# A change to a kernel

A Trainium2 kernel in raw Bass. Each change is traced through the code before it is run; then its result is given, and at the end why.

## The inputs

From the reference program:

~~~python
kernel_name = 'mk_seq_preln_d1_jaxref_r8_418462'
_drawn_inputs = setup_inputs
def setup_inputs(seed: int=0):
    np.random.seed(seed)
    _w = jnp.asarray
    def _L0_attn_setup():
        import jax, jax.numpy as jnp
        import numpy as np
        key = jax.random.key(seed)
        k1, k2, k3 = jax.random.split(key, 3)
        B, S, D, N = (2, 256, 128, 16)
        H = D // N
        x = jax.random.normal(k1, (B, S, D), dtype=jnp.float32)
        W_qkv = jax.random.normal(k2, (N, D, 3 * H), dtype=jnp.float32) / np.sqrt(D).astype(np.float32)
        W_out = jax.random.normal(k3, (N, H, D), dtype=jnp.float32) / np.sqrt(D).astype(np.float32)
        return {'x': x, 'W_qkv': W_qkv, 'W_out': W_out}
    _L0_attn_in = _L0_attn_setup()
    def _L0_ffn_setup():
        import jax, jax.numpy as jnp
        import numpy as np
        E, K = (8, 2)
        B, S, H, F = (2, 256, 128, 512)
        EPS = 1e-12
        def _expert_ffn(xf, Wi_e, bi_e, Wg_e, bg_e, Wo_e, bo_e, g_e, b_e):
            h = jax.nn.gelu(xf @ Wi_e + bi_e, approximate=False) * jax.nn.sigmoid(xf @ Wg_e + bg_e)
            r = xf + (h @ Wo_e + bo_e)
            mu = jnp.mean(r, axis=-1, keepdims=True)
            var = jnp.mean(jnp.square(r - mu), axis=-1, keepdims=True)
            return (r - mu) * jax.lax.rsqrt(var + EPS) * g_e + b_e
        key = jax.random.key(seed)
        ks = jax.random.split(key, 8)
        s = 0.02
        return {'x': jax.random.normal(ks[0], (B, S, H), jnp.float32), 'Wr': jax.random.normal(ks[1], (H, E), jnp.float32) * s, 'br': jnp.zeros((E,), jnp.float32), 'Wi': jax.random.normal(ks[2], (E, H, F), jnp.float32) * s, 'bi': jnp.zeros((E, F), jnp.float32), 'Wg': jax.random.normal(ks[3], (E, H, F), jnp.float32) * s, 'bg': jnp.zeros((E, F), jnp.float32), 'Wo': jax.random.normal(ks[4], (E, F, H), jnp.float32) * s, 'bo': jnp.zeros((E, H), jnp.float32), 'gamma': jnp.ones((E, H), jnp.float32), 'beta': jnp.zeros((E, H), jnp.float32)}
    _L0_ffn_in = _L0_ffn_setup()
    _d = {'L0_attn_x': _L0_attn_in['x'], 'L0_attn_W_qkv': _L0_attn_in['W_qkv'], 'L0_attn_W_out': _L0_attn_in['W_out'], 'L0_ffn_Wr': _L0_ffn_in['Wr'], 'L0_ffn_br': _L0_ffn_in['br'], 'L0_ffn_Wi': _L0_ffn_in['Wi'], 'L0_ffn_bi': _L0_ffn_in['bi'], 'L0_ffn_Wg': _L0_ffn_in['Wg'], 'L0_ffn_bg': _L0_ffn_in['bg'], 'L0_ffn_Wo': _L0_ffn_in['Wo'], 'L0_ffn_bo': _L0_ffn_in['bo'], 'L0_ffn_gamma': _L0_ffn_in['gamma'], 'L0_ffn_beta': _L0_ffn_in['beta']}
    _x0 = _d['L0_attn_x']
    _d['L0_attn_x'] = jax.random.normal(jax.random.fold_in(jax.random.key(seed), 1), (16, 512, 128), dtype=_x0.dtype)
    del _x0
    return _d
def setup_inputs(seed=0):
    import zlib
    import numpy as np
    out = dict(_drawn_inputs(seed))
    spreads = {'L0_ffn_br': (0.0, 0.1),
     'L0_ffn_bi': (0.0, 0.8),
     'L0_ffn_bg': (0.0, 0.8),
     'L0_ffn_bo': (0.0, 0.34),
     'L0_ffn_gamma': (1.0, 0.2),
     'L0_ffn_beta': (0.0, 0.1)}
    factors = {'L0_ffn_Wi': 5.908, 'L0_ffn_Wg': 8.0, 'L0_ffn_Wo': 5.387}
    for name, (base, spread) in spreads.items():
        noise = np.random.default_rng([zlib.crc32(name.encode()), seed]).standard_normal(out[name].shape)
        drawn = base * np.exp(spread * noise) if base else spread * noise
        out[name] = jnp.asarray(drawn.astype(out[name].dtype))
    for name, factor in factors.items():
        out[name] = (out[name] * factor).astype(out[name].dtype)
    return out
~~~

## The kernel

This version passes the check below. Parts that the changes do not touch are left out, as marked.

~~~python
import concourse.bass as bass
from concourse import mybir
from contextlib import ExitStack
def attention_and_routed_experts(nc, x, w_qkv, w_out, wr, br, wi, bi, wg, bg, wo, bo, gamma, beta, out,
                                 BATCHES=16):
    F32, F32R, BF16, I32 = mybir.dt.float32, mybir.dt.float32r, mybir.dt.bfloat16, mybir.dt.int32
    ALU, ACT, AX = mybir.AluOpType, mybir.ActivationFunctionType, mybir.AxisListType
    B, S, D = x.shape
    NH, _, HD3 = w_qkv.shape
    HD = HD3 // 3
    E, _, F = wi.shape
    P = 128
    NT = S // P
    G = 4
    NG = NH // G
# ... lines 16 to 21 left out
    with ctx:
        part = ctx
        def sb(name, shape, dt=F32):
            return part.enter_context(nc.sbuf_tensor(name, shape, dt))
# ... lines 26 to 29 left out
        x1_d = nc.dram_tensor("x1_scratch", (BATCHES * S, D), F32).ap()
        xn2_d = nc.dram_tensor("xn2_scratch", (BATCHES * S, D), F32).ap()
# ... lines 32 to 47 left out
        logits = sb("logits", [P, BATCHES * NT, E])
# ... lines 49 to 60 left out
        q_stack = sb("q_stack", [P, NG, S], F32R)
        k_stack = sb("k_stack", [P, NG, S], F32R)
# ... lines 63 to 89 left out
        x1_done = sem("x1_done")
# ... lines 91 to 95 left out
        q_stacked = [sem(f"q_stacked{g}") for g in range(NG)]
        k_stacked = [sem(f"k_stacked{g}") for g in range(NG)]
# ... lines 98 to 106 left out
        pv_read = sem("pv_read")
# ... lines 108 to 112 left out
        x1_stored = sem("x1_stored")
        xn2_stored = sem("xn2_stored")
# ... lines 115 to 119 left out
        def use(name, b):
            if isinstance(b, int) and b < 0:
                return HEAD.index(name) + 1
            order = MISC_LAST if isinstance(b, int) and b == BATCHES - 1 else MISC
# ... lines 124 to 139 left out
        def items(phase):
            a, bg_, pvg, _, order = phase
            for kind, k in order:
                if kind == "A" and a is None or kind in ("B", "mT") and bg_ is None \
                        or kind in ("PV", "OT") and pvg is None:
                    continue
                yield kind, k
        def passes(eng, body, n):
            if n > 1:
                with eng.Fori(0, n - 1) as b:
                    body(b, False)
            body(n - 1, True)
        def wait_apart(eng, sem_, value):
            if not isinstance(value, int):
                value = eng.to_reg(value)
                eng.wait_ge(consts, 1)
            eng.wait_ge(sem_, value)
        block = attention.enter_context(nc.Block())
        @block.sync
        def _(sp):
            qkv_v = w_qkv.rearrange("n d h -> d n h")
            for w, c in ((wq, 0), (wk, 1), (wv, 2)):
                sp.dma_start(w[:, :].rearrange("d (n h) -> d n h", h=HD),
                             qkv_v[:, :, c * HD:(c + 1) * HD]).then_inc(w_loaded, 16)
            sp.dma_start(wout[:, :], w_out.rearrange("n h d -> (n h) d")).then_inc(w_loaded, 16)
            sp.dma_start(wr_sb[:, :], wr).then_inc(w_loaded, 16)
            sp.dma_start(br_bc[:, :], br.rearrange("(a e) -> a e", a=1).broadcast_to([P, E])).then_inc(w_loaded, 16)
            def load_x(nb):
                if not (isinstance(nb, int) and nb == 0):
                    wait_apart(sp, ln1_done, nb)
                sp.dma_start(x_in[:, :, :], x[nb, :, :].rearrange("(i p) d -> p i d", p=P)).then_inc(x_loaded, 16)
            def stack(nb, first):
                for g in range(NG):
                    if g == 0:
                        wait_apart(sp, hi_done, 2 * nb + 2)
                        wait_apart(sp, lo_done, 2 * nb + 2)
                    if not first:
                        wait_apart(sp, st_written, (nb - 1) * (NG * NB_) + NB_ * (g + 1))
                        wait_apart(sp, kpad_done, (nb - 1) * NH + G * (g + 1))
                    sp.dma_start(q_stack[MROW:P, g, :].bitcast(F32), zeros[MROW:P, :]).then_inc(q_stacked[g], 16)
                    for c in range(TERMS):
                        rows = slice(32 * c, 32 * c + 32)
                        src = slice(32 * g, 32 * g + 32)
# ... lines 183 to 196 stand in the diff
            sp.wait_ge(consts, 1)
# ... lines 198 to 205 stand in the diff
            def c_(ins):
                nonlocal n
                n += 1
                ins.then_inc(const_a, 1)
                pool.wait_ge(const_a, n)
            c_(pool.memset(ident[:, :], 0.0))
            c_(pool.affine_select(out=ident[:, :], in_=ident[:, :], compare_op=ALU.not_equal, fill=1.0, base=0,
                                  pattern=[[-1, P]], channel_multiplier=1))
            c_(pool.tensor_copy(identb[:, :], ident[:, :]))
            c_(pool.memset(maskneg[:, :], 0.0))
            c_(pool.affine_select(out=maskneg[:, :], in_=maskneg[:, :], compare_op=ALU.is_ge, fill=MASK, base=0,
                                  pattern=[[-1, P]], channel_multiplier=1))
            c_(pool.memset(fold[:, :], 0.0))
            for half in (0, -P // 2):
                c_(pool.affine_select(out=fold[:, :], in_=fold[:, :], compare_op=ALU.not_equal, fill=1.0, base=half,
                                      pattern=[[-1, P // 2]], channel_multiplier=1))
            c_(pool.memset(ones_col[:, :], 1.0))
            c_(pool.memset(rowmask[:, :], 1.0))
            for c in range(TERMS):
                part = rowmask[32 * c:32 * c + 32, :]
                c_(pool.affine_select(out=part, in_=part, compare_op=ALU.is_ge, fill=0.0, base=0,
                                      pattern=[[-HD, G]], channel_multiplier=1))
# ... lines 228 to 241 left out
            def causal_zeros(b, g):
                for j in range(G):
                    wait_apart(pool, exp_done, b * (NG * NB_) + NB_ * g + 3 * (j + 1))
# ... lines 245 to 260 left out
            passes(pool, body, BATCHES)
        @block.tensor
        def _(pe):
# ... lines 264 to 282 left out
            def a_step(nb, g, s):
                i, pair = s // 2, s % 2
                n = nb * (NG * NA) + NA * g + s
# ... lines 286 to 289 left out
                if not (isinstance(nb, int) and nb == 0 and g == 0 and s < 2):
                    pe.wait_ge(sa_read, n - 1)
                width = max(2 * P, P * (i + 1))
                for h in range(2):
                    nc.tensor.matmul(sa[:, s % 2, h, 0:width], q_stack[:, g, i * P:(i + 1) * P],
                                     k_pad[:, G * g + 2 * pair + h, 0:width], start=True, stop=True)
                    last = nc.tensor.matmul(sa[:, s % 2, h, i * P:(i + 1) * P], identb[:, :], maskneg[:, :],
                                            start=False, stop=True, skip_group_check=True)
                last.then_inc(sa_written, 1)
            def b_step(b, g, t):
                j, part = t // 3, t % 3
                n = b * (NG * NB_) + NB_ * g + t
                if t == 0:
                    pe.wait_ge(act_sb, b * NG + g + 1)
                if g > 0 or t >= 2:
                    pe.wait_ge(exp_done, n - 1)
                h = G * g + j
                buf = st[:, t % 2, :]
                if part == 0:
                    mm = [(0, 0, 512)]
                elif part == 1:
                    mm = [(1, 0, 384)]
                else:
                    mm = [(3, 0, 256), (2, 256, 256)]
                for kk, at, w in mm:
                    last = nc.tensor.matmul(buf[:, at:at + w], k_pad[:, h, kk * P:(kk + 1) * P],
                                            q_stack[:, g, S - w:S], start=True, stop=True)
                last.then_inc(st_written, 1)
            def pv_part(b, g, kk):
# ... lines 319 to 326 stand in the diff
                                            probs[:, g % 2, j, PT_OFF[kk]:PT_OFF[kk] + w],
                                            start=(kk == 0), stop=True, skip_group_check=True)
                if kk == NT - 1:
                    last.then_inc(pv_written, 1)
            def body(b, last_pass):
                for phase in phases(last_pass):
                    a, bg_, pvg, with_prep, _ = phase
                    if with_prep:
                        prep(b)
                    for kind, k in items(phase):
                        if kind == "A":
                            a_step(b + 1 if a == 0 else b, a, k)
                        elif kind == "mT":
                            misc_free(f"mT{bg_}", b)
                            pe.wait_ge(sa_read, b * (NG * NA) + NA * (bg_ + 1))
                            for i in range(NT):
                                last = nc.tensor.transpose(misc[0:MROW + G, i * P:(i + 1) * P],
                                                           neg_max[:, bg_ % 2, i, :], ident[:, :])
                            last.then_inc(misc_written, 1)
                        elif kind == "B":
                            b_step(b, bg_, k)
                        elif kind == "PV":
                            pv_part(b, pvg, k)
                        elif kind == "V":
# ... lines 351 to 357 stand in the diff
                            last.then_inc(misc_written, 1)
                        elif kind == "RT":
                            misc_free("RT", b)
                            pe.wait_ge(om_done, (b + 1) * NG)
                            for h in range(HD):
                                last = nc.tensor.matmul(misc[:, h * (P // 2):(h + 1) * (P // 2)],
                                                        o_masked[:, h, :, :, :].rearrange("p n i c -> p (n i c)"),
                                                        fold[:, :], start=True, stop=True)
                            last.then_inc(misc_written, 1)
                        elif kind == "R2":
                            misc_free("R2", b)
                            for i in range(NT):
                                last = nc.tensor.transpose(misc[:, i * P:(i + 1) * P], attn_T[:, i * P:(i + 1) * P],
                                                           ident[:, :])
                            last.then_inc(misc_written, 1)
                        elif kind == "XT":
                            misc_free("XT", b)
                            pe.wait_ge(ln2_done, b + 1)
                            for i in range(NT):
                                last = nc.tensor.transpose(misc[:, i * P:(i + 1) * P], xn2[:, i, :], ident[:, :])
                            last.then_inc(misc_written, 1)
                        elif kind == "LG":
                            misc_free("LG", b)
# ... lines 381 to 390 left out
            passes(pe, body, BATCHES)
        @block.scalar
        def _(act):
            act.wait_ge(consts, 1)
            def copy_misc(name, b, out_, in_, scale=1.0, extra=None):
                act.wait_ge(misc_written, use(name, b))
                ins = nc.scalar.activation(out_, in_, ACT.Copy, scale=scale)
                ins.then_inc(misc_read, 1)
                return ins
            def hi_part(name, b, out_, scale):
                act.wait_ge(misc_written, use(name, b))
                nc.scalar.activation(out_, misc[:, :], ACT.Copy, scale=scale).then_inc(hi_done, 1)
            def prep(b):
                copy_misc("xnT", b, xnT[:, :], misc[:, :])
                for c in range(NG):
                    if not (isinstance(b, int) and b < 0):
                        act.wait_ge(q_stacked[c], 16 * (TERMS + 1) * (b + 1))
                        act.wait_ge(k_stacked[c], 16 * TERMS * (b + 1))
                hi_part("Q", b, q_hi[:, :], SCALE)
                hi_part("K", b, k_hi[:, :], 1.0)
            def values(b):
                act.wait_ge(misc_written, use("V", b))
                if not (isinstance(b, int) and b < 0):
                    act.wait_ge(pv_written, (b + 1) * NG)
                nc.scalar.activation(v_aug[:, :, :, 0:HD],
                                     misc[:, :].rearrange("p (i n h) -> p i n h", i=NT, h=HD),
# ... lines 417 to 422 stand in the diff
                for phase in phases(last_pass):
                    a, bg_, pvg, with_prep, _ = phase
                    if with_prep:
                        prep(b)
                    for kind, k in items(phase):
                        if kind == "mT":
                            act.wait_ge(misc_written, use(f"mT{bg_}", b))
                            nc.scalar.activation(q_stack[MROW:MROW + G, bg_, :], misc[MROW:MROW + G, :],
                                                 ACT.Copy).then_inc(act_sb, 1)
                            act.wait_ge(act_sb, b * NG + bg_ + 1)
                            act.sem_inc(misc_read, 1)
                        elif kind == "B":
                            j, part = k // 3, k % 3
                            n = b * (NG * NB_) + NB_ * bg_ + k + 1
                            act.wait_ge(st_written, n)
                            if k == 0 and bg_ >= 2:
                                act.wait_ge(pv_written, b * NG + bg_ - 1)
                            lo, w, at = ((0, 512, 0), (512, 384, 0), (896, 384, 128))[part]
                            nc.scalar.activation(probs[:, bg_ % 2, j, lo:lo + w], st[:, k % 2, at:at + w],
                                                 ACT.Exp).then_inc(exp_done, 1)
                        elif kind == "PV" and k == NT - 1:
                            act.wait_ge(pv_written, b * NG + pvg + 1)
                            if pvg > 0:
                                act.wait_ge(misc_written, use(f"OT{pvg - 1}", b))
                            nc.scalar.activation(pv_sb[:, :], pv[:, :], ACT.Copy).then_inc(pv_read, 1)
# ... lines 448 to 456 left out
            passes(act, body, BATCHES)
        @block.vector
        def _(dve):
# ... lines 460 to 462 left out
            BEFORE, PER_PASS = 2, 2 + NG + 2
            done = [0]
            def link(ins, b, apart=False):
                done[0] += 1
                ins.then_inc(dve_chain, 1)
                if isinstance(b, int) and b < 0:
# ... lines 469 to 473 left out
            def layernorm(src, dst, st_, mv_, rs_, b, var_done, rstd_done, batch, ready):
# ... lines 475 to 482 left out
                for i in range(NT):
                    last = nc.vector.tensor_scalar(dst[:, i, :], src[:, i, :], mv_[:, i, 0:1], rs_[:, i:i + 1],
                                                   ALU.subtract, ALU.mult)
                last.then_inc(ready, 1)
            def prep(b):
                dve.wait_ge(x_loaded, 16 * (b + 2))
                layernorm(x_in, xn, stats, mv, rstd, b, var1_done, rstd1_done, b + 1, ln1_done)
                for c in range(NG):
                    if not (isinstance(b, int) and b < 0):
                        dve.wait_ge(q_stacked[c], 16 * (TERMS + 1) * (b + 1))
                        dve.wait_ge(k_stacked[c], 16 * TERMS * (b + 1))
                for name, hi, lo, scale, k in (("Q", q_hi, q_lo, SCALE, 1), ("K", k_hi, k_lo, 1.0, 2)):
                    dve.wait_ge(hi_done, 2 * (b + 1) + k)
                    nc.vector.scalar_tensor_tensor(lo[:, :], misc[:, :], scale, hi[:, :].bitcast(F32),
                                                   ALU.mult, ALU.subtract).then_inc(lo_done, 1)
                    dve.wait_ge(lo_done, 2 * (b + 1) + k)
                    dve.sem_inc(misc_read, 1)
            def pad_keys(nb, g, first):
                dve.wait_ge(k_stacked[g], 16 * TERMS * (nb + 1))
                if not first:
                    dve.wait_ge(st_written, (nb - 1) * (NG * NB_) + NB_ * (g + 1))
                for j in range(G):
                    nc.vector.tensor_scalar(k_pad[:, G * g + j, :], k_stack[:, g, :].bitcast(F32), rowmask[:, j:j + 1],
                                       None, ALU.mult).then_inc(kpad_done, 1)
            def reduce_step(nb, g, s):
                i, pair = s // 2, s % 2
                n = nb * (NG * NA) + NA * g + s + 1
# ... lines 510 to 519 left out
            def body(b, last_pass):
                done[0] = 0
                k_ = [0]
                for phase in phases(last_pass):
                    a, bg_, pvg, with_prep, _ = phase
# ... lines 525 to 530 left out
                    if pvg == 3 and not last_pass:
                        pad_keys(b + 1, 1, False)
                    for kind, k in items(phase):
                        if kind == "A":
                            nb = b + 1 if a == 0 else b
                            if k == 0:
                                if a >= 2:
                                    dve.wait_ge(misc_written, use(f"mT{a - 2}", b))
                                elif a == 0:
                                    dve.wait_ge(misc_written, use("mT2", b))
                            reduce_step(nb, a, k)
                        elif kind == "OT":
                            dve.wait_ge(misc_written, use(f"OT{pvg}", b))
                            ot = misc[:, :].rearrange("p (i j c) -> p i j c", i=NT, j=G)
                            link(nc.vector.reciprocal(rden[:, :, :], ot[:, :, :, HD]), b)
                            if pvg == 0 and (not isinstance(b, int) or b > 0):
                                dve.wait_ge(misc_written, use("RT", b - 1))
                            for c in range(2):
                                half = slice(c * (P // 2), (c + 1) * (P // 2))
                                dst = o_masked[half, :, G * pvg:G * pvg + G, :, c].rearrange("p h j i -> p i j h")
                                last = nc.vector.tensor_tensor(
                                    dst, ot[half, :, :, 0:HD],
                                    rden[half, :, :].unsqueeze(3).broadcast_to([P // 2, NT, G, HD]), ALU.mult)
                            last.then_inc(om_done, 1)
                            dve.wait_ge(om_done, b * NG + pvg + 1)
                            dve.sem_inc(misc_read, 1)
                        elif kind == "R2":
# ... lines 558 to 568 stand in the diff
                            dve.wait_ge(misc_written, use("LG", b))
                            nc.vector.tensor_tensor(logits[:, bass.ds(b * NT, NT), :],
                                                    misc[:, 0:NT * E].rearrange("p (i e) -> p i e", i=NT),
                                                    br_bc[:, :].unsqueeze(1).broadcast_to([P, NT, E]),
                                                    ALU.add).then_inc(logits_done, 1)
                            dve.wait_ge(logits_done, b + 1)
                            dve.sem_inc(misc_read, 1)
                assert last_pass or done[0] == PER_PASS, done
            passes(dve, body, BATCHES)
        attention.close()
        part = ctx
        TT = BATCHES * NT
        NTOK = TT * P
        UNROLL = 8
# ... lines 583 to 588 stand in the diff
        wo_sb = sb("wo_sb", [P, E * FC * D])
        stage = sb("stage", [P, 4, F])
        b_all = sb("b_all", [P, F])
        b_rest = sb("b_rest", [P, F])
        b_part = sb("b_part", [P, 3, F], BF16)
        b_stack = sb("b_stack", [P, F], BF16)
        b_sel = sb("b_sel", [P, 2 * E * P], BF16)
        bo_bc = sb("bo_bc", [P, E * D])
        gamma_bc = sb("gamma_bc", [P, E * D])
        beta_bc = sb("beta_bc", [P, E * D])
        upper = sb("upper", [P, P], BF16)
        onesb = sb("onesb", [P, P], BF16)
        iota_e = sb("iota_e", [P, E])
        iota_p = sb("iota_p", [P, P])
        iota_s = sb("iota_s", [P, TILES])
        iota_t = sb("iota_t", [P, TT])
        value = sb("value", [P, TT, 2])
        slot_id = sb("slot_id", [P, TILES])
# ... lines 607 to 614 stand in the diff
        iota_i = sb("iota_i", [P, max(2 * TT, TILES, P)], I32)
        shifted = sb("shifted", [P, TT, E])
        ex = sb("ex", [P, TT, E])
        pr = sb("pr", [P, TT, E])
        pr2 = sb("pr2", [P, TT, E])
        tmp = sb("tmp", [P, TT, E])
        oh = [sb(f"oh{c}", [P, TT, E]) for c in range(2)]
        chosen = sb("chosen", [P, TT, E], BF16)
        mx = sb("mx", [P, TT])
        sm = sb("sm", [P, TT])
        pm = sb("pm", [P, TT, 2])
        first = sb("first", [P, TT])
        tot = sb("tot", [P, E, TT])
        cum = sb("cum", [P, E, TT])
        cmp_ = sb("cmp_", [P, E, TT])
        one_t = sb("one_t", [P, E * TT])
        slot = sb("slot", [P, E, TT])
        count = sb("count", [P, E])
        start = sb("start", [P, E])
        ntile = sb("ntile", [P, E])
        tend = sb("tend", [P, E])
        base = sb("base", [P, E])
        slot2 = sb("slot2", [P, TT, 2])
        slot_i = sb("slot_i", [P, TT, 2], I32)
        part_i = sb("part_i", [P, TT, 2], I32)
        cmp_s = sb("cmp_s", [P, TILES, E])
        exp_f = sb("exp_f", [P, TILES])
        tab_f = sb("tab_f", [P, 3, TILES])
        tab_i = sb("tab_i", [P, TILES], I32)
        counts_ps = pb("counts_ps", [P, 2, TT * E])
        table_ps = pb("table_ps", [P, TILES])
# ... lines 646 to 658 left out
        onehot_done = sem("onehot_done")
        onehot_used = sem("onehot_used")
# ... lines 661 to 664 left out
        def _(sp):
            for k in range(2 * E):
                m, e = k // E, k % E
                if k >= 4:
                    sp.wait_ge(w_lo_done, k - 3)
                sp.dma_start(stage[:, k % 4, :], (wi, wg)[m][e, :, :]).then_inc(stage_loaded[k % 4], 16)
                if k == 3:
                    sp.wait_ge(bias_done, 1)
                    for c in range(3):
                        sp.dma_start(b_all[32 * c:32 * c + E, :], bi).then_inc(bias_loaded, 16)
                        sp.dma_start(b_all[32 * c + E:32 * c + 2 * E, :], bg).then_inc(bias_loaded, 16)
            for e in range(E):
                sp.dma_start(wo_sb[:, e * FC * D:(e + 1) * FC * D].rearrange("p (c d) -> p c d", c=FC),
                             wo[e, :, :].rearrange("(c p) d -> p c d", p=P)).then_inc(ffn_loaded, 16)
            for dst, src in ((bo_bc, bo), (gamma_bc, gamma), (beta_bc, beta)):
                sp.dma_start(dst[:, :], src.rearrange("e d -> (e d)").rearrange("(a n) -> a n", a=1)
                             .broadcast_to([P, E * D])).then_inc(ffn_loaded, 16)
            sp.wait_ge(ffn_loaded, 16 * (E + 3))
        @block.gpsimd
        def _(pool):
# ... lines 685 to 690 left out
            def iota(dst, width, step, base_, mult):
                c_(pool.iota(iota_i[:, 0:width], pattern=[[step, width]], base=base_, channel_multiplier=mult))
# ... lines 693 to 700 left out
            iota(iota_p[:, :], P, 1, 0, 0)
            iota(iota_s[:, :], TILES, 1, 0, 0)
            c_(pool.iota(iota_i[:, 0:2 * TT], pattern=[[2 * P, TT], [1, 2]], base=1, channel_multiplier=2))
            c_(pool.tensor_copy(value[:, :, :].rearrange("p t c -> p (t c)"), iota_i[:, 0:2 * TT]))
            iota(slot_id[:, :], TILES, P, 2 * NTOK + 1, 1)
            c_(pool.memset(b_sel[:, :], 0.0))
            for c in range(3):
                rows = b_sel[32 * c:32 * c + 32, :].rearrange("r (m q) -> r m q", q=P)
                c_(pool.affine_select(out=rows, in_=rows, compare_op=ALU.not_equal, fill=1.0, base=0,
                                      pattern=[[-1, 2 * E], [0, P]], channel_multiplier=1))
            c_(pool.memset(b_stack[:, :], 0.0))
            pool.memset(iota_i[:, 0:1], 0).then_inc(r_ready, 1)
        @block.scalar
        def _(act):
            act.wait_ge(shifted_done, 1)
            nc.scalar.activation(ex[:, :, :], shifted[:, :, :], ACT.Exp).then_inc(exp_ready, 1)
            for k in range(2 * E):
                m, e = k // E, k % E
                act.wait_ge(stage_loaded[k % 4], 16 * (k // 4 + 1))
                nc.scalar.activation(w_hi[m][:, e * F:(e + 1) * F], stage[:, k % 4, :],
                                     ACT.Copy).then_inc(w_hi_done, 1)
        @block.tensor
        def _(pe):
            pe.wait_ge(r_ready, 1)
            pe.wait_ge(chosen_done, 1)
            rhs = chosen[:, :, :].rearrange("p t e -> p (t e)")
# ... lines 727 to 737 stand in the diff
        def _(dve):
            V = nc.vector
            n = 0
            def link(ins):
                nonlocal n
                n += 1
                ins.then_inc(r_chain, 1)
                dve.wait_ge(r_chain, n)
            def low_part(k):
                m, e = k // E, k % E
                dve.wait_ge(w_hi_done, k + 1)
                V.tensor_tensor(w_lo[m][:, e * F:(e + 1) * F], stage[:, k % 4, :],
                                w_hi[m][:, e * F:(e + 1) * F].bitcast(F32), ALU.subtract).then_inc(w_lo_done, 1)
            def over_e(ap):
                return ap.unsqueeze(2).broadcast_to([P, TT, E])
            ie = iota_e[:, :].unsqueeze(1).broadcast_to([P, TT, E])
            V.memset(b_all[:, :], 0.0).then_inc(bias_done, 1)
            link(V.tensor_reduce(mx[:, :], logits[:, :, :], AX.X, ALU.max))
            V.tensor_tensor(shifted[:, :, :], logits[:, :, :], over_e(mx[:, :]), ALU.subtract).then_inc(shifted_done, 1)
            dve.wait_ge(r_ready, 1)
            dve.wait_ge(exp_ready, 1)
            link(V.tensor_reduce(sm[:, :], ex[:, :, :], AX.X, ALU.add))
            link(V.reciprocal(sm[:, :], sm[:, :]))
            link(V.tensor_tensor(pr[:, :, :], ex[:, :, :], over_e(sm[:, :]), ALU.mult))
            src = pr
            for c in range(2):
                link(V.tensor_reduce(pm[:, :, c], src[:, :, :], AX.X, ALU.max))
                link(V.tensor_tensor(tmp[:, :, :], src[:, :, :], over_e(pm[:, :, c]), ALU.is_lt))
                link(V.scalar_tensor_tensor(tmp[:, :, :], tmp[:, :, :], BIG, ie, ALU.mult, ALU.add))
                link(V.tensor_reduce(first[:, :], tmp[:, :, :], AX.X, ALU.min))
                link(V.tensor_tensor(oh[c][:, :, :], ie, over_e(first[:, :]), ALU.is_equal))
                if c == 0:
                    link(V.scalar_tensor_tensor(pr2[:, :, :], oh[0][:, :, :], -2.0, pr[:, :, :], ALU.mult, ALU.add))
# ... lines 771 to 774 left out
            V.tensor_tensor(weight[:, :, :], pm[:, :, :], sm[:, :].unsqueeze(2).broadcast_to([P, TT, 2]), ALU.mult)
# ... lines 776 to 780 left out
            link(V.tensor_tensor_scan(cum[:, :, :].rearrange(flat), one_t[:, :], tot[:, :, :].rearrange(flat), 0.0,
                                      ALU.mult, ALU.add))
# ... lines 783 to 785 left out
            link(V.tensor_tensor(cmp_[:, :, :], count[:, :].unsqueeze(2).broadcast_to([P, E, TT]),
                                 iota_t[:, :].unsqueeze(1).broadcast_to([P, E, TT]), ALU.is_gt))
            link(V.tensor_reduce(ntile[:, :], cmp_[:, :, :], AX.X, ALU.add))
            link(V.tensor_tensor_scan(tend[:, :], one_t[:, 0:E], ntile[:, :], 0.0, ALU.mult, ALU.add))
            link(V.tensor_tensor(base[:, :], tend[:, :], ntile[:, :], ALU.subtract))
            link(V.scalar_tensor_tensor(base[:, :], base[:, :], float(P), start[:, :], ALU.mult, ALU.subtract))
            link(V.tensor_tensor(slot[:, :, :], cum[:, :, :], tot[:, :, :], ALU.subtract))
            link(V.tensor_tensor(slot[:, :, :], slot[:, :, :], base[:, :].unsqueeze(2).broadcast_to([P, E, TT]),
                                 ALU.add))
            link(V.tensor_tensor(slot[:, :, :], slot[:, :, :], within, ALU.add))
            for c in range(2):
                link(V.tensor_tensor(tmp[:, :, :], oh[c][:, :, :], slot[:, :, :].rearrange("p e t -> p t e"), ALU.mult))
                link(V.tensor_reduce(slot2[:, :, c], tmp[:, :, :], AX.X, ALU.add))
            link(V.tensor_copy(slot_i[:, :, :], slot2[:, :, :]))
            link(V.tensor_single_scalar(part_i[:, :, :], slot_i[:, :, :], P - 1, ALU.bitwise_and))
            link(V.tensor_copy(row_f[:, :], part_i[:, :, :].rearrange("p t c -> p (t c)")))
            link(V.tensor_single_scalar(part_i[:, :, :], slot_i[:, :, :], P.bit_length() - 1, ALU.logical_shift_right))
            link(V.tensor_copy(tile_f[:, :], part_i[:, :, :].rearrange("p t c -> p (t c)")))
            link(V.tensor_tensor(cmp_s[:, :, :], iota_s[:, :].unsqueeze(2).broadcast_to([P, TILES, E]),
                                 tend[:, :].unsqueeze(1).broadcast_to([P, TILES, E]), ALU.is_ge))
            link(V.tensor_reduce(exp_f[:, :], cmp_s[:, :, :], AX.X, ALU.add))
            link(V.tensor_scalar(exp_f[:, :], exp_f[:, :], float(E - 1), None, ALU.min))
            link(V.tensor_copy(expert[:, :], exp_f[:, :]))
# ... lines 809 to 822 stand in the diff
            link(V.tensor_copy(b_part[:, 0, :], b_all[:, :]))
            link(V.tensor_tensor(b_rest[:, :], b_all[:, :], b_part[:, 0, :], ALU.subtract))
            link(V.tensor_copy(b_part[:, 1, :], b_rest[:, :]))
            link(V.tensor_tensor(b_all[:, :], b_rest[:, :], b_part[:, 1, :], ALU.subtract))
# ... lines 827 to 833 stand in the diff
            link(V.tensor_scalar(tab_f[:, 0, :], tab_f[:, 0, :], 1.0, None, ALU.subtract))
            link(V.tensor_tensor(tab_f[:, 1, :], tab_f[:, 0, :], tab_f[:, 1, :], ALU.add))
            link(V.tensor_copy(table[:, :, 1], tab_f[:, 1, :]))
            link(V.tensor_scalar(tab_f[:, 2, :], tab_f[:, 0, :], 0.0, None, ALU.max))
            link(V.tensor_copy(tab_i[:, :], tab_f[:, 2, :]))
            V.tensor_single_scalar(table[:, :, 0], tab_i[:, :], 1, ALU.logical_shift_right).then_inc(table_done, 1)
            dve.wait_ge(table_done, 1)
        route.close()
        part = ctx
        NX, NR = 8, 4
        idx = sb("idx", [P, NX, 2], I32)
        xg = sb("xg", [P, NX, D])
        xg_hi = sb("xg_hi", [P, 2, P], F32R)
        xg_lo = sb("xg_lo", [P, 2, P], F32R)
        gelu = sb("gelu", [P, 2, F])
        gate = sb("gate", [P, 2, F])
        hid = sb("hid", [P, 2, F])
        hidT = sb("hidT", [P, 2, F])
        xb = sb("xb", [P, 2, D])
        res = sb("res", [P, NR, D])
        st6 = sb("st6", [P, 2, 6])
        mean_var = sb("mean_var", [P, NR, 2])
        inv_dev = sb("inv_dev", [P, NR])
# ... lines 857 to 877 left out
        def rounds(s, u, n):
            return 16 * (s // n + 1) if isinstance(s, int) else (s - u % n) * (16 // n) + 16
        def stages(eng, stage_fns):
            most = max(lag for lag, _ in stage_fns)
            def step(s, u):
                for lag, fn in stage_fns:
                    if isinstance(s, int) and not 0 <= s - lag < TILES:
# ... lines 885 to 890 left out
            full = TILES // UNROLL - (1 if peel_last else 0)
            if full > 1:
                with eng.Fori(1, full) as k:
                    for u in range(UNROLL):
                        step(k * UNROLL + u, u)
            for s in range(max(full, 1) * UNROLL, TILES + most):
                step(s, s % UNROLL)
        @block.gpsimd
        def _(pool):
            def gather(s, u):
                if not (isinstance(s, int) and s < NX):
                    pool.wait_ge(res_done, s - (NX - 1))
                    pool.wait_ge(scattered[u % NR], rounds(s, u, NR) - 32)
                pool.tensor_copy(idx[:, u, :], table[:, bass.ds(s, 1), :].rearrange("p a c -> p (a c)"))\
                    .then_inc(idx_done, 1)
                wait_apart(pool, idx_done, s + 1)
                pool.indirect_dma_start(xg[:, u, :], None, xn2_d[0:NTOK, :],
                                        bass.IndirectOffsetOnAxis(idx[:, u, 0:1], 0)).then_inc(gathered[u], 16)
# ... lines 909 to 913 left out
            def scatter(s, u):
                wait_apart(pool, z_done, s + 1)
                pool.indirect_dma_start(y2_d, bass.IndirectOffsetOnAxis(idx[:, u, 1:2], 0), z[:, u % NR, :], None)\
                    .then_inc(scattered[u % NR], 16)
            stages(pool, [(3, deviation), (4, scatter), (-3, gather)])
            for r in range(NR):
                pool.wait_ge(scattered[r], 16 * (TILES // NR))
        @block.tensor
        def _(pe):
            def transpose_x(s, u):
                pe.wait_ge(gathered[u], rounds(s, u, NX))
                if not (isinstance(s, int) and s < 1):
                    pe.wait_ge(xlo_done, s)
                nc.tensor.transpose(xt_ps[:, :], xg[:, u, :], ident[:, :]).then_inc(xt_written, 1)
            def up(s, u):
                b2 = u % 2
                e = nc.tensor.value_load(expert[0:1, bass.ds(s, 1)], min_val=0, max_val=E - 1)
                pe.wait_ge(xlo_done, s + 1)
                pe.wait_ge(xhi_done, s + 1)
                if not (isinstance(s, int) and s < 2):
                    pe.wait_ge(gate_done, s - 1)
                for m, dst in ((0, up_i), (1, up_g)):
                    nc.tensor.matmul(dst[:, b2, :], b_sel[:, bass.ds(e * P + m * E * P, P)], b_stack[:, :],
                                     start=True, stop=False)
                    hi = w_hi[m][:, bass.ds(e * F, F)]
                    lo = w_lo[m][:, bass.ds(e * F, F)]
# ... lines 940 to 943 left out
            def down(s, u):
                e = nc.tensor.value_load(expert[0:1, bass.ds(s, 1)], min_val=0, max_val=E - 1)
                pe.wait_ge(hidT_done, s + 1)
                if not (isinstance(s, int) and s < 1):
                    pe.wait_ge(res_done, s)
                for c in range(FC):
                    last = nc.tensor.matmul(y_ps[:, :], hidT[:, u % 2, c * P:(c + 1) * P],
                                            wo_sb[:, bass.ds(e * (FC * D) + c * D, D)],
                                            start=(c == 0), stop=(c == FC - 1))
                last.then_inc(y_written, 1)
            def transpose_h(s, u):
                pe.wait_ge(hid_done, s + 1)
                if not (isinstance(s, int) and s < 1):
# ... lines 957 to 963 left out
        def _(act):
            def activations(s, u):
                act.wait_ge(up_written, s + 1)
                if not (isinstance(s, int) and s < 2):
# ... lines 968 to 971 left out
            def evacuate_h(s, u):
                act.wait_ge(ht_written, s + 1)
                if not (isinstance(s, int) and s < 2):
                    act.wait_ge(y_written, s - 1)
                nc.scalar.activation(hidT[:, u % 2, :], ht_ps[:, :], ACT.Copy, scale=0.5).then_inc(hidT_done, 1)
            def high_x(s, u):
                act.wait_ge(xt_written, s + 1)
                if not (isinstance(s, int) and s < 2):
# ... lines 980 to 983 left out
        def _(dve):
            V = nc.vector
            def product(s, u):
                dve.wait_ge(gelu_done, s + 1)
                dve.wait_ge(gate_done, s + 1)
                if not (isinstance(s, int) and s < 2):
                    dve.wait_ge(ht_written, s - 1)
                V.scalar_tensor_tensor(hid[:, u % 2, :], gate[:, u % 2, :], 1.0, gelu[:, u % 2, :], ALU.add,
                                       ALU.mult).then_inc(hid_done, 1)
            def low_x(s, u):
                dve.wait_ge(xhi_done, s + 1)
                if not (isinstance(s, int) and s < 2):
# ... lines 996 to 998 left out
            def add_bias(s, u):
                e = nc.vector.value_load(expert[0:1, bass.ds(s, 1)], min_val=0, max_val=E - 1)
                dve.wait_ge(gathered[u], rounds(s, u, NX))
                V.tensor_tensor(xb[:, u % 2, :], xg[:, u, :], bo_bc[:, bass.ds(e * D, D)], ALU.add)\
# ... lines 1003 to 1017 left out
            def normalise(s, u):
                r = u % NR
                dve.wait_ge(dev_done, s + 1)
                if not (isinstance(s, int) and s < NR):
                    dve.wait_ge(scattered[r], rounds(s, u, NR) - 16)
                V.tensor_scalar(z[:, r, :], res[:, r, :], mean_var[:, r, 0:1], inv_dev[:, r:r + 1], ALU.subtract,
                                ALU.mult).then_inc(z_chain, 1)
            def scale(s, u):
                e_of[0] = nc.vector.value_load(expert[0:1, bass.ds(s, 1)], min_val=0, max_val=E - 1)
                dve.wait_ge(z_chain, 2 * s + 1)
                V.tensor_tensor(z[:, u % NR, :], z[:, u % NR, :], gamma_bc[:, bass.ds(e_of[0] * D, D)],
                                ALU.mult).then_inc(z_chain, 1)
            def shift(s, u):
                dve.wait_ge(z_chain, 2 * s + 2)
                V.tensor_tensor(z[:, u % NR, :], z[:, u % NR, :], beta_bc[:, bass.ds(e_of[0] * D, D)],
# ... lines 1033 to 1040 left out
        def _(sp):
            x1_v = x1_d.rearrange("(g i p) d -> g p i d", p=P, i=NT)
            y2_v = y2_d[0:2 * NTOK, :].rearrange("(g i p c) d -> g p i (c d)", p=P, i=NT, c=2)
            def load(g, u):
                sp.dma_start(y1[:, u, :, :], x1_v[g, :, :, :]).then_inc(comb_loaded[u], 16)
                sp.dma_start(y2[:, u, :, :], y2_v[g, :, :, :]).then_inc(comb_loaded[u], 16)
            out_v = out.rearrange("b (i p) d -> b p i d", p=P)
            def store(g, u):
                sp.wait_ge(comb_done, g + 1)
                sp.dma_start(out_v[g, :, :, :], acc[:, u, :, :]).then_inc(out_stored[u], 16)
# ... lines 1051 to 1056 left out
            for u in range(2):
                sp.wait_ge(out_stored[u], 16 * (GROUPS // 2))
        @block2.vector
        def _(dve):
            V = nc.vector
            for g in range(GROUPS):
# ... lines 1063 to 1066 left out
                for i in range(NT):
                    t = g * NT + i
                    last = V.scalar_tensor_tensor(acc[:, u, i, :], y2[:, u, i, 0:D], weight[:, t, 0:1],
                                                  y1[:, u, i, :], ALU.mult, ALU.add)
                last.then_inc(c_chain, 1)
                dve.wait_ge(c_chain, g + 1)
                for i in range(NT):
                    t = g * NT + i
                    last = V.scalar_tensor_tensor(acc[:, u, i, :], y2[:, u, i, D:2 * D], weight[:, t, 1:2],
                                                  acc[:, u, i, :], ALU.mult, ALU.add)
# ... lines 1077 to 1095 left out
~~~

## The check

Each version is built for the chip and then run in the instruction-level simulator with its race detector on. The run must end, and the outputs must be finite and agree with the reference within bounds. A version can fail by a data race, a semaphore race, a deadlock, NaN or inf, wrong values, a read of memory that it has not written, or a refusal by the build. The simulator fills memory that was never written with NaN and refuses most reads of bytes that still belong to an earlier tile.

## Change 1, to the kernel above

~~~diff
--- before.py
+++ after.py
@@ -183,14 +183,14 @@
                         sp.dma_start(q_stack[rows, g, :].bitcast(F32), (q_hi, q_lo, q_hi)[c][src, :].bitcast(F32)).then_inc(q_stacked[g], 16)
                         sp.dma_start(k_stack[rows, g, :].bitcast(F32), (k_hi, k_hi, k_lo)[c][src, :].bitcast(F32)).then_inc(k_stacked[g], 16)
             def body(b, last):
-                wait_apart(sp, x1_done, b)
+                wait_apart(sp, x1_done, b + 1)
                 sp.dma_start(x_res[:, :, :], x[b, :, :].rearrange("(i p) d -> p i d", p=P)).then_inc(xres_loaded, 16)
                 if not last:
                     load_x(b + 1)
                     stack(b + 1, False)
                 rows = x1_d.rearrange("(b i p) d -> b p i d", p=P, i=NT)
                 rows2 = xn2_d.rearrange("(b i p) d -> b p i d", p=P, i=NT)
-                wait_apart(sp, x1_done, b + 1)
+                wait_apart(sp, x1_done, b + 2)
                 sp.dma_start(rows[b, :, :, :], x1[:, :, :]).then_inc(x1_stored, 16)
                 wait_apart(sp, ln2_done, b + 1)
                 sp.dma_start(rows2[b, :, :, :], xn2[:, :, :]).then_inc(xn2_stored, 16)
@@ -198,8 +198,8 @@
             load_x(0)
             stack(0, True)
             passes(sp, body, BATCHES)
-            sp.wait_ge(x1_stored, 16 * BATCHES)
-            sp.wait_ge(xn2_stored, 16 * BATCHES)
+            sp.wait_ge(x1_stored, 16 * BATCHES + 1)
+            sp.wait_ge(xn2_stored, 16 * BATCHES + 1)
         @block.gpsimd
         def _(pool):
             n = 0
@@ -319,8 +319,7 @@
                 if kk == 0:
                     pe.wait_ge(masked, b * (NG * NB_) + NB_ * (g + 1))
                     pe.wait_ge(vaug_done, b + 1)
-                    if not (isinstance(b, int) and b == 0 and g == 0):
-                        pe.wait_ge(pv_read, b * NG + g)
+                    pe.wait_ge(pv_read, b * NG + g + 1)
                 for j in range(G):
                     w = S - kk * P
                     last = nc.tensor.matmul(pv[32 * j:32 * j + 32, kk * P:S], v_aug[:, kk, G * g + j, :],
@@ -351,7 +350,7 @@
                             values(b)
                         elif kind == "OT":
                             misc_free(f"OT{pvg}", b)
-                            pe.wait_ge(pv_read, b * NG + pvg + 1)
+                            pe.wait_ge(pv_read, b * NG + pvg + 2)
                             for i in range(NT):
                                 last = nc.tensor.transpose(misc[:, i * P:(i + 1) * P], pv_sb[:, i * P:(i + 1) * P],
                                                            ident[:, :])
@@ -417,6 +416,10 @@
                                      ACT.Copy).then_inc(vaug_done, 1)
                 act.wait_ge(vaug_done, b + 2)
                 act.sem_inc(misc_read, 1)
+            act.sem_inc(pv_read, 1)
+            act.sem_inc(x1_done, 1)
+            act.sem_inc(x1_stored, 1)
+            act.sem_inc(xn2_stored, 1)
             prep(-1)
             values(-1)
             def body(b, last_pass):
@@ -558,11 +561,11 @@
                             dve.wait_ge(misc_written, use("R2", b))
                             dve.wait_ge(xres_loaded, 16 * (b + 1))
                             if not isinstance(b, int) or b > 0:
-                                dve.wait_ge(x1_stored, 16 * b)
-                                dve.wait_ge(xn2_stored, 16 * b)
+                                dve.wait_ge(x1_stored, 16 * b + 1)
+                                dve.wait_ge(xn2_stored, 16 * b + 1)
                             nc.vector.tensor_tensor(x1[:, :, :], misc[:, :].rearrange("p (i d) -> p i d", i=NT),
                                                     x_res[:, :, :], ALU.add).then_inc(x1_done, 1)
-                            dve.wait_ge(x1_done, b + 1)
+                            dve.wait_ge(x1_done, b + 2)
                             dve.sem_inc(misc_read, 1)
                             layernorm(x1, xn2, stats2, mv2, rstd2, b, var2_done, rstd2_done, b, ln2_done)
                         elif kind == "LG":
@@ -583,6 +586,7 @@
         TILES = -(-(2 * TT + E - 1) // UNROLL) * UNROLL
         FC = F // P
         BIG = 2.0 * E
+        OH = 4
         y2_d = nc.dram_tensor("y2_scratch", (2 * NTOK + TILES * P, D), F32).ap()
         w_hi = [sb(n, [P, E * F], F32R) for n in ("wi_hi", "wg_hi")]
         w_lo = [sb(n, [P, E * F], F32R) for n in ("wi_lo", "wg_lo")]
@@ -607,8 +611,8 @@
         weight = sb("weight", [P, TT, 2])
         row_f = sb("row_f", [P, TT * 2])
         tile_f = sb("tile_f", [P, TT * 2])
-        one_r = sb("one_r", [P, 2, P])
-        one_s = sb("one_s", [P, 2, TILES])
+        one_r = sb("one_r", [P, OH, P])
+        one_s = sb("one_s", [P, OH, TILES])
         table = sb("table", [P, TILES, 2], I32)
         expert = sb("expert", [P, TILES], I32)
         route = part = ExitStack()
@@ -727,11 +731,12 @@
             nc.tensor.matmul(counts_ps[:, 0, :], upper[:, :], rhs, start=True, stop=True)
             nc.tensor.matmul(counts_ps[:, 1, :], onesb[:, :], rhs, start=True, stop=True).then_inc(counts_done, 1)
             pe.wait_ge(table_zero, 1)
-            nc.tensor.matmul(table_ps[:, :], one_r[:, 0, :], one_s[:, 0, :], start=True, stop=True)\
-                .then_inc(onehot_used, 1)
-            with pe.Fori(0, TT) as t:
-                for c in range(2):
-                    pe.wait_ge(onehot_done, 2 * t + (c + 1))
+            for c in range(OH):
+                nc.tensor.matmul(table_ps[:, :], one_r[:, 0, :], one_s[:, 0, :], start=(c == 0), stop=True,
+                                 skip_group_check=True).then_inc(onehot_used, 1)
+            with pe.Fori(0, 2 * TT // OH) as t:
+                for c in range(OH):
+                    pe.wait_ge(onehot_done, OH * t + (c + 1))
                     nc.tensor.matmul(table_ps[:, :], one_r[:, c, :], one_s[:, c, :], start=False, stop=True,
                                      skip_group_check=True).then_inc(onehot_used, 1)
         @block.vector
@@ -809,14 +814,14 @@
             link(V.memset(one_r[:, 0, :], 0.0))
             V.memset(one_s[:, 0, :], 0.0).then_inc(table_zero, 1)
             vals = value[:, :, :].rearrange("p t c -> p (t c)")
-            dve.wait_ge(onehot_used, 1)
-            with dve.Fori(0, TT) as t:
-                for c in range(2):
-                    dve.wait_ge(onehot_used, 2 * t + c)
-                    V.tensor_scalar(one_r[:, c, :], iota_p[:, :], row_f[:, bass.ds(2 * t + c, 1)], None,
+            dve.wait_ge(onehot_used, OH)
+            with dve.Fori(0, 2 * TT // OH) as t:
+                for c in range(OH):
+                    dve.wait_ge(onehot_used, OH * t + c + 1)
+                    V.tensor_scalar(one_r[:, c, :], iota_p[:, :], row_f[:, bass.ds(OH * t + c, 1)], None,
                                     ALU.is_equal)
-                    V.tensor_scalar(one_s[:, c, :], iota_s[:, :], tile_f[:, bass.ds(2 * t + c, 1)],
-                                    vals[:, bass.ds(2 * t + c, 1)], ALU.is_equal, ALU.mult).then_inc(onehot_done, 1)
+                    V.tensor_scalar(one_s[:, c, :], iota_s[:, :], tile_f[:, bass.ds(OH * t + c, 1)],
+                                    vals[:, bass.ds(OH * t + c, 1)], ALU.is_equal, ALU.mult).then_inc(onehot_done, 1)
             for k in range(2 * E):
                 low_part(k)
             dve.wait_ge(bias_loaded, 16 * 6)
@@ -827,7 +832,7 @@
             link(V.tensor_copy(b_part[:, 2, :], b_all[:, :]))
             for c in range(3):
                 V.tensor_copy(b_stack[32 * c:32 * c + 2 * E, :], b_part[32 * c:32 * c + 2 * E, c, :])
-            dve.wait_ge(onehot_used, 2 * TT + 1)
+            dve.wait_ge(onehot_used, 2 * TT + OH)
             link(V.tensor_copy(tab_f[:, 0, :], table_ps[:, :]))
             link(V.tensor_scalar(tab_f[:, 1, :], tab_f[:, 0, :], 0.5, None, ALU.is_lt))
             link(V.tensor_tensor(tab_f[:, 1, :], tab_f[:, 1, :], slot_id[:, :], ALU.mult))
~~~

### Trace

1. The hunks in order:
   - sync `body`: `x1_done` thresholds b and b+1 become b+1 and b+2.
   - sync tail: `x1_stored` and `xn2_stored` final waits become 16·16+1 = 257.
   - tensor `pv_part`: the guarded wait on `pv_read` becomes unconditional at b·NG+g+1.
   - tensor `OT`: `pv_read` threshold becomes b·NG+pvg+2.
   - scalar: four `act.sem_inc(..., 1)` before `prep(-1)`.
   - vector `R2`: `x1_stored` and `xn2_stored` become 16b+1, and the own `x1_done` wait becomes b+2.
   - routing: `OH = 4`; `one_r`, `one_s` get 4 slots.
   - routing tensor: four zero matmuls into `table_ps`, and a loop of 2·TT//OH trips.
   - routing vector: loop thresholds and column indices in OH, and the last wait 2·TT+OH.

2. Seed order on the scalar engine. The block starts `act.wait_ge(consts, 1)`, then only function definitions, then the four `sem_inc`, then `prep(-1)` and `values(-1)`. `consts` comes from the gpsimd queue, which waits for its own `const_a` in the printed lines. So the seeds wait on nothing that needs a seed. Could the first sync wait hang? Sync reaches `wait_apart(sp, x1_done, 1)` only after `stack(0, True)`, which waits `hi_done >= 2`. Those increments come from `hi_part` inside `prep(-1)`, behind the seeds in the scalar stream. The seed has been issued by then; no cycle.

3. `x1_done` counts. The seed makes 1. Pass b=0: sync waits 1, loads `x_res`; vector waits `xres_loaded >= 16`, adds, increments to 2; vector waits b+2 = 2; sync waits 2 and stores `x1`. Pass 7: sync waits 8 (seed plus seven adds), so the previous reader of `x_res` is finished; then vector makes 9 and sync's store waits 9. Pass 15: 16, then 17. Can two different increments meet the wait for 1? The vector add needs `xres_loaded`, whose DMA is issued behind that very wait. Only the seed can meet it, and 2 needs both.

4. `x1_stored` is now incremented both by the scalar sequencer (+1) and by DMAs (+16). The Trainium skill's DMA page advises a dedicated semaphore that is 0 at first DMA use, with waits at multiples of 16. This departs from that advice, so the ambiguity must be tested. Its danger is a partial DMA count filling a threshold.
   - b=0 in the loop: the vector waits for 1. The first store is issued after `x1_done >= 2`, which the vector raises behind this wait; no DMA increment can be present. Only the seed meets it.
   - b=1: the wait is 17. Available are the seed 1 and store 0's 16; store 1 waits `x1_done >= 3`, behind the vector's wait. So 17 needs all sixteen increments and the seed.
   - b=15: 241 = 15·16+1; store 15 is still gated. Final: 257 = 256+1.
   - The seed precedes any store: sync passed `hi_done >= 2`, and `hi_part` follows the `sem_inc` in the scalar queue.
   A partial count therefore never satisfies a wait. `xn2_stored` has the same arithmetic: store b is gated by `ln2_done >= b+1`, from `layernorm` after the vector's wait. Two writers of one semaphore are thus ordered. Whether a builder objects to mixing kinds of increment, no line shows; some risk stays there.

5. `pv_read`. Old: the first (b=0,g=0) skipped, later waits b·4+g. New: seed 1, so each threshold rises by one. (0,0): wait 1, met by the seed alone, since the first activation increment needs `pv_written >= 1`, produced after this wait. (0,1): wait 2, seed plus evacuation of group 0. (7,2): 7·4+2+1 = 31, seed plus 30 evacuations, exactly the groups before it. (15,3): 64. `OT` for (0,0) waits 2: seed plus its own evacuation. For (15,3): 60+3+2 = 65 = 1+64, reachable. The scalar `PV` item waits `pv_written`, and the `pv_read` wait ahead of that in `pv_part` asks only for the seed and the evacuations of the groups before it, so no ring closes.

6. Are there unshifted waits on these four semaphores in the omitted parts? The printed uses are all shifted. The omitted lines are unchanged and cannot be inspected; no printed line suggests another user.

7. Routing sizes. TT = 16·4 = 64, TILES = ceil(143/8)·8 = 144. `one_r` is 4·128·4 = 2048 B and `one_s` 4·144·4 = 2304 B per partition; growth is 2176 B. The large printed buffers here are `w_hi` and `w_lo` 64 KiB, `wo_sb` 16 KiB, three broadcasts 12 KiB, `stage` 8 KiB, and the routing scratch tens of KiB. That is far under the roughly 208 KiB usable on the SBUF page, and the growth is small.

8. Zero matmuls. `one_r[:, 0]` memset is followed through `link`, `one_s[:, 0]` memset raises `table_zero`, and tensor waits for it. All four matmuls read slot 0 only, so slots 1 to 3 are not read unwritten. c=0 has `start=True`, clearing the bank's bits and overwriting with zeros; c=1..3 have `start=False` and add zero. The output is 576 B, inside one 2 KiB bank. `onehot_used` ends at 4. The PSUM page's rule of first matmul clearing, rest accumulating, is kept.

9. Slot reuse by hand. Vector waits `onehot_used >= 4` first, so slot 0's four readers are finished before it is overwritten. t=0, c=0..3: waits 1..4, already met; the slots have no other reader. t=1, c=0: wait 5 = 4+1, the matmul of t=0,c=0, the previous reader of slot 0. t=16, c=2: wait 67 = 4+63; the matmul for (15,2) is number 15·4+2+1 = 63. t=31, c=3: wait 128 = 4+124, matmul (30,3) being the 124th. Each wait is exact.

10. Tensor side: (0,0) waits `onehot_done >= 1`, (16,2) waits 67, (31,3) waits 128. Vector raises one per pair, on the second `tensor_scalar`. Is the preceding `one_r` write covered? It is issued earlier on the same queue, strict FIFO on the TensorE page, with the semaphore on the later instruction; the VectorE page describes the pipeline drain before a following op. The changed slot width adds no different operand pattern or quadrant: all start at partition 0.

11. Coverage. 2·TT//OH = 32 trips of 4 give columns 0..127 of `row_f`, `tile_f` and `vals`, each 128 wide, with no remainder. Each element is visited once, so the table sum is unchanged. The final wait 2·64+4 = 132 equals 4+128, so `table_ps` is read only after the last matmul, and no PE write shares its bank with that read.

12. Could the deeper ring deadlock? Vector at (1,0) needs the matmul (0,0), which needs only `onehot_done >= 1`. The tensor never needs a slot ahead of the vector. Progress is assured; `low_part` comes after the loop and does not feed it.

13. Weighing: every counter closes on first, middle and last trips. The riskiest new access is the mixed semaphore `x1_stored`, closed by `wait_apart(sp, x1_done, b + 2)`, which holds the next store until the vector has passed its 16b+1 wait. The next riskiest is slot reuse, closed by `dve.wait_ge(onehot_used, OH * t + c + 1)`. The forecast is a pass, with a remainder for the mixed increment kinds and unseen lines.

Verdict before the run: it passes the check (chance of passing: 84 in 100).

### Result

The version passed the check.

## Why change 1 passed

A near version failed with a data race:

~~~text
RaceCondition: Single-core race (core 0)
WRITE(one_r) without proper synchronization with prior op READ(one_r) which is PE instruction #5093, but this WRITE is only synchronized with PE instructions through #5092.
Prior Instruction I-2732 :  PE Matmult wait:S[onehot_done]>=R[PE_tmp_2729] out=[dt.float32@table_ps_set:[[136, 128], [1, 136]]] in=[dt.float32@one_s_set:[[544, 128], [1, 136]], dt.float32@one_r_set:[[512, 128], [1, 128]]] start_tensor_calc=False stop_tensor_calc=True tile_size=(128, 128) tile_position=(0, 0)  update:S[onehot_used]++1
[cut]
~~~

From that version to this one:

~~~diff
--- before.py
+++ after.py
@@ -732,6 +732,7 @@
             nc.tensor.matmul(counts_ps[:, 1, :], onesb[:, :], rhs, start=True, stop=True).then_inc(counts_done, 1)
             pe.wait_ge(table_zero, 1)
-            nc.tensor.matmul(table_ps[:, :], one_r[:, 0, :], one_s[:, 0, :], start=True, stop=True)\
-                .then_inc(onehot_used, OH + 1)
+            for c in range(OH):
+                nc.tensor.matmul(table_ps[:, :], one_r[:, 0, :], one_s[:, 0, :], start=(c == 0), stop=True,
+                                 skip_group_check=True).then_inc(onehot_used, 1)
             with pe.Fori(0, 2 * TT // OH) as t:
                 for c in range(OH):
@@ -814,4 +815,5 @@
             V.memset(one_s[:, 0, :], 0.0).then_inc(table_zero, 1)
             vals = value[:, :, :].rearrange("p t c -> p (t c)")
+            dve.wait_ge(onehot_used, OH)
             with dve.Fori(0, 2 * TT // OH) as t:
                 for c in range(OH):
@@ -831,5 +833,5 @@
             for c in range(3):
                 V.tensor_copy(b_stack[32 * c:32 * c + 2 * E, :], b_part[32 * c:32 * c + 2 * E, c, :])
-            dve.wait_ge(onehot_used, 2 * TT + OH + 1)
+            dve.wait_ge(onehot_used, 2 * TT + OH)
             link(V.tensor_copy(tab_f[:, 0, :], table_ps[:, :]))
             link(V.tensor_scalar(tab_f[:, 1, :], tab_f[:, 0, :], 0.5, None, ALU.is_lt))
~~~

The place most easily broken is reuse of a slot of `one_r` and `one_s` on the second trip. The rule comes from the code: the value that `onehot_used` holds before the loop must match the loop's threshold, `OH * t + c + 1`.

Here four zero matmuls add 1 each, so the loop starts at 4. At t=1, c=0 the wait is for 5, which needs the loop matmul of t=0, c=0, the last reader of slot 0. `dve.wait_ge(onehot_used, OH)` is needed as well: all four zero matmuls read slot 0, and the wait for 1 at t=0, c=0 would cover only one of them.

In the near version one zero matmul carried `.then_inc(onehot_used, OH + 1)`. Its 5 alone met the wait for 5, so slot 0 could be overwritten while the matmul of t=0, c=0 was still reading. Every later reuse was one reader short too.

The message agrees: the write of `one_r` is ordered through PE instruction #5092, while the reader is #5093, a matmul that waits on `onehot_done`. Likely these are the zero matmul and the first loop matmul; the message does not give the trip. The pass is the simulator's; a chip was not run.

The trace in hindsight. The forecast was right. Step 9 decided it, with "wait 5 = 4+1", and steps 8 and 9 cover the four readers of slot 0.

Step 7 is false: "TILES = ceil(143/8)·8 = 144". 2·64+8−1 is 135, so TILES is 136, as the message prints. `one_s` is 2176 B, not 2304, and the growth 2112 B, not 2176. Step 8's "576 B" is 544 B; still inside one bank.

Step 10 cites the drain, which the VectorE page says is no data-visibility fence. Step 6 rested on left-out lines. Step 5 is wrong that the old wait was skipped at b=0, g=0: with `BATCHES` at 16 the first pass runs inside `Fori`, where `b` is not a Python int, so the old code waited there for 0, which is met at once. The pass settles, for the build and simulator, the mixed increments on `x1_stored`, which depart from the DMA page's advice that the semaphore be 0 at first DMA use; a chip was not run.

To carry over. When a ring's semaphore is pre-charged before the loop, compare the starting value with the first reuse threshold: that wait must require the slot's last reader, and a pre-charge one too high drops exactly that reader.
